# A change to a kernel

A Trainium2 kernel in raw Bass. Each change is traced through the code before it is run; then its result is given, and at the end why.

## The inputs

From the reference program:

~~~python
kernel_name = 'mk_adaln_d1_jaxref_r4_9f3fa3'
~~~

The reference program's inputs, by name, type and shape:

~~~text
L0_attn_x: float32 [1, 4096, 256]
L0_attn_mem: float32 [64, 256]
L0_attn_wq: float32 [256, 256]
L0_attn_wk: float32 [256, 256]
L0_attn_wv: float32 [256, 256]
L0_attn_wo: float32 [256, 256]
L0_attn_w1: float32 [1024, 256]
L0_attn_b1: float32 [1024]
L0_attn_w2: float32 [256, 1024]
L0_attn_b2: float32 [256]
L0_attn_lin1: float32 [256, 256]
L0_attn_lin2: float32 [256, 256]
L0_attn_alpha: float32 []
L0_attn_theta: float32 []
L0_ffn_wg: float32 [64, 256]
L0_ffn_shared_w1: float32 [1536, 256]
L0_ffn_shared_w2: float32 [256, 768]
L0_ffn_expert_w1: float32 [64, 1536, 256]
L0_ffn_expert_w2: float32 [64, 256, 768]
L0_c: float32 [1, 256]
L0_wmod: float32 [256, 1536]
~~~

## The kernel

This version passes the check below. Parts that the changes do not touch are left out, as marked.

~~~python
from contextlib import ExitStack
import concourse.bass as bass
from concourse import mybir
F32 = mybir.dt.float32
F32R = mybir.dt.float32r
BF16 = mybir.dt.bfloat16
I32 = mybir.dt.int32
U32 = mybir.dt.uint32
ALU = mybir.AluOpType
ACT = mybir.ActivationFunctionType
AX = mybir.AxisListType.X
P = 128
# ... lines 13 to 19 left out
TOKENS = 4096
TILES = TOKENS // P
CH = 512
TPC = CH // P
CHUNKS = TOKENS // CH
E = 64
TOPK = 8
FFN = 768
FC = FFN // P
CAP = 160
# ... lines 30 to 46 left out
def mm_split(nc, out, w, x, first, last):
    pairs = ((w[0], x[0]), (w[0], x[1]), (w[1], x[0]))
    for i, (a, b) in enumerate(pairs):
        ins = nc.tensor.matmul(out, a, b, start=first and i == 0, stop=last and i == 2, skip_group_check=True)
# ... lines 51 to 90 left out
def memory_stage(nc, T, buf, psum, S):
    with ExitStack() as ctx:
# ... lines 93 to 162 left out
        def bank(b, n=CH):
            return psum[b][:, 0:n]
        def mm(out, lhsT, rhs, first, last):
            return nc.tensor.matmul(out, lhsT, rhs, start=first, stop=last, skip_group_check=True)
# ... lines 167 to 176 left out
        def _(sp):
# ... lines 178 to 196 left out
            load_chunks(range(3, CHUNKS))
            sp.wait_ge(S("stats"), CHUNKS)
# ... lines 199 to 243 left out
        def _(pool):
# ... lines 245 to 292 left out
            def body(n, p, more):
# ... lines 294 to 304 left out
                if more:
# ... lines 306 to 333 left out
        def _(act):
# ... lines 335 to 360 left out
            def body(n, p, more):
# ... lines 362 to 399 left out
                if more:
# ... lines 401 to 432 left out
        def _(dve):
# ... lines 434 to 471 left out
            def deviations():
                dve.wait_ge(S("stats"), CHUNKS)
# ... lines 474 to 521 left out
            def body(n, p, mask, loads):
# ... lines 523 to 550 left out
                if not known(n, 1):
                    statistics(range(6, CHUNKS))
                    deviations()
                if loads is not None:
# ... lines 555 to 577 left out
                if loads is not None:
# ... lines 579 to 638 left out
        def _(pe):
# ... lines 640 to 674 left out
            def gradient(m, p, tail=False):
# ... lines 676 to 678 left out
                for j in range(4):
                    if j == 0:
                        pe.wait_ge(S("probT_lo" if tail else "v"), m + 1 if tail else n + 1)
                    elif j > 1 and not tail:
# ... lines 683 to 687 left out
                for j in range(4, 8):
                    if j < 6 and not tail:
# ... lines 690 to 703 left out
            def body(n, p, more):
# ... lines 705 to 752 left out
                if more:
# ... lines 754 to 790 left out
            gradient(LAST, 0, tail=True)
# ... lines 792 to 805 left out
def token_stage(nc, T, buf, psum, S):
    with ExitStack() as ctx:
# ... lines 808 to 815 left out
        s2T = split("s2T", [P, FC, D])
        before = sb("before", [P, P], BF16)
# ... lines 818 to 835 left out
        hm = sb("hm", [P, TPC, D])
# ... lines 837 to 858 left out
        def bank(b, n=CH):
            return psum[b][:, 0:n]
        def mm(out, lhsT, rhs, first, last):
            return nc.tensor.matmul(out, lhsT, rhs, start=first, stop=last, skip_group_check=True)
# ... lines 863 to 870 left out
        gT, sil, gTs = hidden, [hidden[:, FC + p, :] for p in range(2)], h2
        x2_last, hm_last = xT, swaT
        s2_raw = hidden[:, 0:FC // 2, :].rearrange("p j n -> p (j n)")
# ... lines 874 to 883 left out
        def _(sp):
# ... lines 885 to 889 left out
            def load_swaT(c):
                wait_past(sp, S("parts"), c)
                sp.dma_start(swaT[:], swaT_tiles[:, tiles(c), :]).then_inc(S("swaT_in"), 16)
            def load(c):
                wait_past(sp, S("x2"), c)
                sp.dma_start(x[:], x_rows[:, tiles(c), :]).then_inc(S("x_in"), 16)
            def store(c):
                sp.wait_ge(S("base"), 2 * c)
                sp.dma_start(out_rows[:, tiles(c - 1), :], base[:]).then_inc(S("base_out"), 16)
            load_xT(0)
            sp.dma_start(s1_raw, T["s1T"].rearrange("p k n -> p (k n)")).then_inc(S("s1_in"), 16)
            load_swaT(0)
            sp.dma_start(linT[:], T["linT"]).then_inc(S("lin_in"), 16)
            sp.dma_start(wgT[:], T["wgT"]).then_inc(S("wg_in"), 16)
            load(0)
            load_xT(1)
            sp.wait_ge(S("h2_low"), 4)
            sp.dma_start(s2_raw, T["s2T"].rearrange("p k n -> p (k n)")).then_inc(S("s2_in"), 16)
            load_xT(2)
            load_swaT(1)
            load(1)
            with sp.Fori(1, CHUNKS - 2) as c:
                load_xT(c + 2)
                load_swaT(c + 1)
                store(c)
                load(c + 1)
            load_swaT(CHUNKS - 1)
            store(CHUNKS - 2)
            load(CHUNKS - 1)
            store(CHUNKS - 1)
            sp.wait_ge(S("gT_low"), CHUNKS * FC)
            sp.dma_start(buf["early"][:, 0:DC * 2 * FFN], T["e1T"][0].rearrange("p k f -> p (k f)"))\
              .then_inc(S("w1_first"), 16)
            store(CHUNKS)
            sp.wait_ge(S("base_out"), 16 * CHUNKS)
            sp.wait_ge(S("w1_first"), 16)
        @block.gpsimd
        def _(pool):
            pool.memset(before[:], 1.0)
            pool.memset(every[:], 1.0)
            pool.memset(carry[:], 0.0).then_inc(S("set"), 1)
            pool.wait_ge(S("set"), 1)
            pool.affine_select(out=before[:], in_=before[:], compare_op=ALU.is_gt, fill=0.0, base=0,
                               pattern=[[1, P]], channel_multiplier=-1)
            pool.iota(slot_base[:], pattern=[[CAP, E]], base=1, channel_multiplier=0,
                      allow_small_or_imprecise_dtypes=True)
            pool.iota(token[:], pattern=[[P, TPC]], base=0, channel_multiplier=1).then_inc(S("route_const"), 1)
            def scatter(c):
                pool.wait_ge(S("index"), c)
                for t in range(TPC):
                    wait_apart(pool, S("row_part"), (c - 1) * TPC + t + 1, S("passed_pool"))
                    pool.tensor_copy(row[:, t % 2, :, D + 1:D + 2].bitcast(I32),
                                     token[:, t:t + 1].unsqueeze(1).to_broadcast([P, TOPK, 1])).then_inc(S("row"), 1)
                    wait_apart(pool, S("row"), (c - 1) * TPC + t + 1, S("passed_pool"))
                    for k in range(TOPK):
                        pool.indirect_dma_start(
                            out=T["slots"], out_offset=bass.IndirectOffsetOnAxis(ap=index[:, t, k:k + 1], axis=0),
                            in_=row[:, t % 2, k, :], in_offset=None,
                            bounds_check=last_slot, oob_is_err=False).then_inc(S(f"row_out{t % 2}"), 16)
                pool.tensor_scalar(token[:], token[:], float(CH), None, ALU.add).then_inc(S("token"), 1)
                pool.wait_ge(S("token"), c)
            last_slot = pool.to_reg(E * CAP - 1)
            scatter(1)
            with pool.Fori(2, CHUNKS + 1) as c:
                scatter(c)
            pool.wait_ge(S("row_out0"), CHUNKS * TPC // 2 * TOPK * 16)
            pool.wait_ge(S("row_out1"), CHUNKS * TPC // 2 * TOPK * 16)
        @block.scalar
        def _(act):
            def late(c):
                for g in range(2):
                    act.wait_ge(S("hT_mm"), 2 * c - 1 + g)
                    act.copy(hT[:, :, g * D:(g + 1) * D],
                             bank(g).rearrange("p (k t) -> p k t", k=DC)).then_inc(S("hT"), 1)
                act.wait_ge(S("hT"), 2 * c)
                act.copy(flat(hTs[0][:]), flat(hT[:])).then_inc(S("hT_high"), 1)
                act.wait_ge(S("lg"), c)
                act.activation(gate[:], lg[:], ACT.Exp).then_inc(S("gate_exp"), 1)
            def late_row(c, t, hm):
                act.wait_ge(S("w8"), (c - 1) * TPC + t + 1)
# ... lines 970 to 976 stand in the diff
                for j in range(FC):
                    act.wait_ge(S("sh_mm"), (c - 1) * 2 * FC + 2 * j + 1)
                    wait_past(act, S("gT"), (c - 1) * FC + max(j - 1, 0))
                    act.activation(sil[j % 2], bank(BANK_SH[2 * j]), ACT.Silu).then_inc(S("sil"), 1)
                    if j > 0:
                        high(j - 1)
# ... lines 983 to 988 stand in the diff
                act.wait_ge(S("xT_in"), 16 * (c + 1))
                wait_past(act, S("z_mm"), c * HC)
                act.copy(xTs[0][:], xT[:]).then_inc(S("xT_high"), 1)
            def body(c, after, more):
                for j in range(HC + 1):
                    if j < HC:
                        act.wait_ge(S("z_mm"), c * HC + j + 1)
                        wait_past(act, S("so_mm"), 2 * (c - 1))
                        act.activation(hidden[:, j, :], bank(BANK_Z[j]), ACT.Silu, bias=b1c[:, j:j + 1])\
                           .then_inc(S("h2"), 1)
                    if j > 0:
                        act.wait_ge(S("h2"), c * HC + j)
                        wait_past(act, S("om_mm"), 2 * c)
                        act.copy(h2[0][:, j - 1, :], hidden[:, j - 1, :]).then_inc(S("h2_high"), 1)
                if after:
                    late(c)
                if not after:
                    act.wait_ge(S("s1_in"), 16)
                    act.copy(flat(s1T[0][:]), s1_raw).then_inc(S("s1_high"), 1)
                if more:
                    x_high(c + 1)
                for g, (dst, banks) in enumerate(((g1, (5, 6)), (g2, (7, 0)))):
                    for m in range(DC):
                        act.wait_ge(S("lin_mm"), c * 4 + 2 * g + m + 1)
                        wait_past(act, S("mT_mm"), 2 * c)
                        if g == 1:
                            wait_past(act, S("base_out"), (c - 1) * 16)
# ... lines 1016 to 1022 stand in the diff
            act.copy(flat(s2T[0][:]), s2_raw).then_inc(S("s2_high"), 1)
            act.wait_ge(S("s2_low"), 1)
            body(1, True, True)
# ... lines 1026 to 1032 stand in the diff
            dve.wait_ge(S("route_const"), 1)
            def low(out, raw, high):
                return dve.tensor_tensor(out, raw, high.bitcast(F32), ALU.subtract)
            def x_low(c):
                dve.wait_ge(S("xT_high"), c + 1)
                low(xTs[1][:], xT[:], xTs[0][:]).then_inc(S("xT_low"), 1)
            def h2_low(c):
                for g in range(4):
                    dve.wait_ge(S("h2_high"), c * HC + 2 * g + 2)
                    part = slice(2 * g, 2 * g + 2)
                    low(flat(h2[1][:, part, :]), flat(hidden[:, part, :]), flat(h2[0][:, part, :]))\
                        .then_inc(S("h2_low"), 1)
            def route(c):
                lp = bank(2, TPC * E).rearrange("p (t e) -> p t e", t=TPC)
                dve.wait_ge(S("gate_mm"), c)
                dve.tensor_reduce(lmax[:], lp, AX, ALU.max).then_inc(S("lmax"), 1)
                dve.wait_ge(S("lmax"), c)
                dve.tensor_tensor(lg[:], lp, wide(lmax[:], E), ALU.subtract).then_inc(S("lg"), 1)
                dve.wait_ge(S("hT_high"), c)
                low(flat(hTs[1][:]), flat(hT[:]), flat(hTs[0][:])).then_inc(S("hT_low"), 1)
                dve.wait_ge(S("gate_exp"), c)
                dve.tensor_reduce(gsum[:], gate[:], AX, ALU.add).then_inc(S("gsum"), 1)
                dve.wait_ge(S("gsum"), c)
                dve.reciprocal(grec[:], gsum[:]).then_inc(S("grec"), 1)
                dve.wait_ge(S("grec"), c)
                dve.tensor_tensor(gate[:], gate[:], wide(grec[:], E), ALU.mult).then_inc(S("gate"), 1)
                wait_apart(dve, S("gate"), c, S("passed_dve"))
                for t in range(TPC):
                    ins = dve.max(top[:, t, :], gate[:, t, :])
                ins.then_inc(S("top"), 1)
                wait_apart(dve, S("top"), c, S("passed_dve"))
                for t in range(TPC):
                    dve.match_replace(out=rest[:, t, :], in_to_replace=top[:, t, :], in_values=gate[:, t, :],
                                      imm_value=-1.0)
                dve.tensor_reduce(wsum[:], top[:], AX, ALU.add).then_inc(S("rest"), 1)
                dve.wait_ge(S("rest"), c)
                dve.tensor_scalar(wsum[:], wsum[:], F32_EPS, None, ALU.max)
                dve.tensor_scalar(chosen_b[:], rest[:], 0.0, None, ALU.is_lt)
                dve.tensor_scalar(chosen[:], rest[:], 0.0, None, ALU.is_lt).then_inc(S("chosen"), 1)
                dve.wait_ge(S("chosen"), c)
                dve.reciprocal(wrec[:], wsum[:]).then_inc(S("wrec"), 1)
                dve.wait_ge(S("wrec"), c)
                dve.tensor_tensor(gate[:], gate[:], wide(wrec[:], E), ALU.mult).then_inc(S("weight"), 1)
            def slots_of(c):
                dve.wait_ge(S("rank_mm"), c)
                for t in range(TPC):
                    wait_past(dve, S("carry"), (c - 1) * TPC + t)
                    dve.tensor_tensor(rank[:, t, :], psum[1][:, D + t * E:D + (t + 1) * E], carry[:], ALU.add)\
                       .then_inc(S("rank"), 1)
                    dve.wait_ge(S("rank"), (c - 1) * TPC + t + 1)
                    dve.tensor_tensor(carry[:], carry[:], psum[1][:, t * E:(t + 1) * E], ALU.add)\
                       .then_inc(S("carry"), 1)
                dve.scalar_tensor_tensor(out=fits[:], in0=rank[:], scalar=float(CAP), in1=chosen[:],
                                         op0=ALU.is_lt, op1=ALU.mult)
                dve.tensor_tensor(slot[:], rank[:], slot_base[:].unsqueeze(1).to_broadcast([P, TPC, E]), ALU.add)\
                   .then_inc(S("fits"), 1)
                dve.wait_ge(S("fits"), c)
                dve.tensor_tensor(slot[:], slot[:], fits[:], ALU.mult).then_inc(S("slot"), 1)
                wait_apart(dve, S("slot"), c, S("passed_dve"))
                for t in range(TPC):
                    ins = dve.max(slot8[:, t, :], slot[:, t, :])
                ins.then_inc(S("slot8"), 1)
                dve.wait_ge(S("slot8"), c)
                dve.tensor_scalar(off[:], slot8[:], 1.0, float(OFF_LIST), ALU.is_lt, ALU.mult).then_inc(S("off"), 1)
                dve.wait_ge(S("off"), c)
                wait_past(dve, S("row_out0"), (c - 1) * 2 * TOPK * 16)
                wait_past(dve, S("row_out1"), (c - 1) * 2 * TOPK * 16)
                dve.scalar_tensor_tensor(out=index[:], in0=slot8[:], scalar=-1.0, in1=off[:], op0=ALU.add,
                                         op1=ALU.add).then_inc(S("index"), 1)
            def weights_of(c, t):
                if t == 0:
                    dve.wait_ge(S("weight"), c)
                    wait_past(dve, S("row_part"), (c - 1) * TPC)
                wait_past(dve, S("w8"), (c - 1) * TPC + t)
                for k in range(TOPK):
                    ins = dve.scalar_tensor_tensor(out=picked[:, k, :], in0=slot[:, t, :],
                                                   scalar=slot8[:, t, k:k + 1], in1=gate[:, t, :],
                                                   op0=ALU.is_equal, op1=ALU.mult, accum_out=w8[:, t, k:k + 1])
                ins.then_inc(S("w8"), 1)
            def merge(c):
# ... lines 1113 to 1118 left out
            def gT_low(c, j):
                dve.wait_ge(S("gT_high"), (c - 1) * FC + j + 1)
                low(gTs[1][:, j, :], gT[:, j, :], gTs[0][:, j, :]).then_inc(S("gT_low"), 1)
            def shared(c, weights):
                for j in range(FC):
                    if j in weights:
                        weights_of(c, j)
                    dve.wait_ge(S("sil"), (c - 1) * FC + j + 1)
                    dve.wait_ge(S("sh_mm"), (c - 1) * 2 * FC + 2 * j + 2)
                    wait_past(dve, S("so_mm"), (c - 1) * 2)
                    dve.tensor_tensor(gT[:, j, :], bank(BANK_SH[2 * j + 1]), sil[j % 2], ALU.mult)\
                       .then_inc(S("gT"), 1)
                    if j > 0:
                        gT_low(c, j - 1)
                gT_low(c, FC - 1)
            def base_rows(c, merges, x2):
                dve.wait_ge(S("merged"), merges)
                for g in range(2):
                    dve.wait_ge(S("so_mm"), 2 * c - 1 + g)
                    wait_past(dve, S("base_out"), (c - 1) * 16)
                    dve.tensor_tensor(base[:, 2 * g:2 * g + 2, :], bank(6 + g).rearrange("p (t d) -> p t d", t=2),
                                      mod[:, 5, :].unsqueeze(1).to_broadcast([P, 2, D]), ALU.mult)\
                       .then_inc(S("base_raw"), 1)
                    dve.wait_ge(S("base_raw"), 2 * c - 1 + g)
                    dve.tensor_tensor(base[:, 2 * g:2 * g + 2, :], base[:, 2 * g:2 * g + 2, :],
                                      x2[:, 2 * g:2 * g + 2, :], ALU.add).then_inc(S("base"), 1)
            def residual(c, x2, hm, last):
                dve.wait_ge(S("x_in"), 16 * (c + 1))
                for g in range(2):
                    dve.wait_ge(S("mT_mm"), 2 * c + g + 1)
                    if g == 0 and not last:
                        wait_past(dve, S("base"), 2 * c)
                    dve.tensor_tensor(x2[:, 2 * g:2 * g + 2, :], bank(2 + g).rearrange("p (t d) -> p t d", t=2),
                                      mod[:, 2, :].unsqueeze(1).to_broadcast([P, 2, D]), ALU.mult)\
                       .then_inc(S("x2_raw"), 1)
                dve.wait_ge(S("x2_raw"), 2 * c + 2)
                dve.tensor_tensor(x2[:], x2[:], x[:], ALU.add).then_inc(S("x2"), 1)
                dve.wait_ge(S("x2"), c + 1)
                for t in range(TPC):
                    ins = dve.bn_stats(stats[:, t, :], x2[:, t, :])
                ins.then_inc(S("stats"), 1)
                wait_apart(dve, S("stats"), c + 1, S("passed_dve"))
                for t in range(TPC):
                    ins = dve.bn_aggr(moments[:, t, :], stats[:, t, :])
                ins.then_inc(S("moments"), 1)
                dve.wait_ge(S("moments"), c + 1)
                inverse_sqrt(dve, S("rstd"), c, rstd[:], moments[:, :, 1], half[:])
                if not last:
                    wait_past(dve, S("hT_mm"), 2 * c)
                    wait_past(dve, S("row_part"), c * TPC)
                for t in range(TPC):
                    ins = dve.tensor_scalar(hm[:, t, :], x2[:, t, :], moments[:, t, 0:1], rstd[:, t:t + 1],
                                            ALU.subtract, ALU.mult)
                ins.then_inc(S("hn"), 1)
                dve.wait_ge(S("hn"), c + 1)
                dve.tensor_tensor(hm[:], hm[:], rows_of(mod[:, 4, :]), ALU.mult).then_inc(S("hscaled"), 1)
                dve.wait_ge(S("hscaled"), c + 1)
                dve.tensor_tensor(hm[:], hm[:], rows_of(mod[:, 3, :]), ALU.add).then_inc(S("hm"), 1)
            def body(c, after, more):
                h2_low(c)
                if after:
                    route(c)
                for m in range(DC):
                    dve.wait_ge(S("om_mm"), 2 * c + m + 1)
                    wait_past(dve, S("parts"), c)
                    dve.tensor_scalar(block_of(om, m), by_tile(bank(3 + m)), b2c[:, m:m + 1], None, ALU.add)\
                       .then_inc(S("om"), 1)
                if after:
                    slots_of(c)
                if after and more:
                    shared(c, range(TPC))
                elif after:
                    weights_of(c, 0)
                else:
                    dve.wait_ge(S("s1_high"), 1)
                    low(flat(s1T[1][:]), s1_raw, flat(s1T[0][:])).then_inc(S("s1_low"), 1)
                merge(c)
                if not after:
                    dve.wait_ge(S("s2_high"), 1)
                    low(flat(s2T[1][:]), s2_raw, flat(s2T[0][:])).then_inc(S("s2_low"), 1)
                if more:
                    x_low(c + 1)
                if more:
                    if after:
                        base_rows(c, c + 1, x2)
                    residual(c, x2, hm, False)
                else:
# ... lines 1206 to 1211 stand in the diff
            body(1, True, True)
# ... lines 1213 to 1219 stand in the diff
        @block.tensor
        def _(pe):
            def turn(out, src):
                return nc.tensor.transpose(out, src, ident[:])
            def turn_rows(c, hm):
                pe.wait_ge(S("hm"), c)
                for g in range(2):
                    for b in range(4):
                        k, t = b // 2, 2 * g + b % 2
                        ins = turn(psum[g][:, b * P:(b + 1) * P], hm[:, t, k * P:(k + 1) * P])
                    ins.then_inc(S("hT_mm"), 1)
            def gates(c):
                pe.wait_ge(S("hT"), 2 * c)
                for t in range(TPC):
                    for k in range(DC):
                        ins = mm(psum[2][:, t * E:(t + 1) * E], hT[:, k, t * P:(t + 1) * P], wgT[:, k, :],
                                 k == 0, k == DC - 1)
                ins.then_inc(S("gate_mm"), 1)
            def ranks(c):
                pe.wait_ge(S("chosen"), c)
# ... lines 1240 to 1246 stand in the diff
                        pe.wait_ge(S("x2_raw"), 2 * c + i + 1)
                    if i == 0:
                        pe.wait_ge(S("lg"), c)
                        pe.wait_ge(S("hT_low"), c)
                    if not tail:
                        if i == 1:
                            pe.wait_ge(S("om"), 2 * c + 2)
                        if i in (3, 4, 5, 6):
                            pe.wait_ge(S("gated"), 4 * c + i - 2)
                    if i == 7:
                        pe.wait_ge(S("carry"), c * TPC)
                    if i >= 8:
                        pe.wait_ge(S("gT"), (c - 1) * FC + (i - 8) // 2 + 1)
                    col = (FC + j if part == 0 else j) * P
                    for k in range(DC):
# ... lines 1262 to 1267 stand in the diff
                            if g == 0 and t == 0:
                                pe.wait_ge(S("gT_low"), (c - 1) * FC + max(k, 2) + 1)
                            ins = mm_split(nc, psum[6 + g][:, t * D:(t + 1) * D],
                                           cut(gTs, slice(None), k, slice((2 * g + t) * P, (2 * g + t + 1) * P)),
                                           cut(s2T, slice(None), k, slice(None)), k == 0, k == FC - 1)
                    ins.then_inc(S("so_mm"), 1)
            def gate_of_attention(c, m):
                for k in range(DC):
                    ins = mm(bank(5 + m), linT[:, 0, k, m * P:(m + 1) * P], block_of(swaT, k), k == 0, k == DC - 1)
                ins.then_inc(S("lin_mm"), 1)
            def body(c, after, last=False):
                pe.wait_ge(S("xT_low"), c + 1)
                for j in range(HC):
                    if j in (2, 3):
                        wait_past(pe, S("x2_raw"), 2 * c - 3 + j)
                    if j == 6 and after:
                        wait_past(pe, S("base_raw"), 2 * c - 2)
                    for k in range(DC):
                        ins = mm_split(nc, bank(BANK_Z[j]), cut(w1T, slice(None), k, slice(j * P, (j + 1) * P)),
                                       [block_of(a, k) for a in xTs], k == 0, k == DC - 1)
                    ins.then_inc(S("z_mm"), 1)
                if not after:
                    pe.wait_ge(S("lin_in"), 16)
                pe.wait_ge(S("swaT_in"), 16 * (c + 1))
                pe.wait_ge(S("h2"), c * HC + 6)
                gate_of_attention(c, 0)
                if after:
                    turn_rows(c, hm)
                pe.wait_ge(S("h2"), c * HC + 7)
                gate_of_attention(c, 1)
                if after:
                    gates(c)
                pe.wait_ge(S("h2"), c * HC + 5)
                for m in range(DC):
                    for k in range(HC):
                        if m == 0 and k % 2 == 0:
                            pe.wait_ge(S("h2_low"), c * 4 + k // 2 + 1)
                        ins = mm_split(nc, bank(3 + m), cut(w2T, slice(None), k, slice(m * P, (m + 1) * P)),
                                       cut(h2, slice(None), k, slice(None)), k == 0, k == HC - 1)
                    ins.then_inc(S("om_mm"), 1)
                if after:
                    ranks(c)
                for k in range(DC):
                    pe.wait_ge(S("om"), 2 * c + k + 1)
                    for m in range(DC):
                        ins = mm(bank((7, 0)[m]), linT[:, 1, k, m * P:(m + 1) * P], block_of(om, k), k == 0, k == DC - 1)
# ... lines 1314 to 1320 stand in the diff
                for g in range(2):
                    for b in range(4):
                        t, k = 2 * g + b // 2, b % 2
# ... lines 1324 to 1330 stand in the diff
            pe.wait_ge(S("s2_low"), 1)
            body(1, True)
# ... lines 1333 to 1342 stand in the diff
            return ctx.enter_context(nc.sbuf_tensor("c_" + name, shape, dt))
        mod, ident = buf["mod"], buf["ident"]
        w1 = [buf["early"][:, 0:DC * 2 * FFN].rearrange("p (k f) -> p k f", k=DC), sb("w1_1", [P, DC, 2 * FFN])]
        w2 = [sb(f"w2_{p}", [P, FC, D]) for p in range(2)]
        xa = [sb(f"xa{q}", [P, ROW]) for q in range(4)]
        xb = [sb(f"xb{q}", [CAP_B, ROW]) for q in range(4)]
        xT = [sb(f"xT{p}", [P, DC, CAP]) for p in range(2)]
        sil = sb("sil", [P, FC, CAP])
        gT = [sb(f"gT{p}", [P, FC, CAP]) for p in range(2)]
        yT = sb("yT", [P, DC, CAP])
        ya = sb("ya", [P, D])
        yb = sb("yb", [CAP_B, D])
        H = FC // 2
        Y_BANK = (5, 7)
        def mm(out, lhsT, rhs, first, last):
            return nc.tensor.matmul(out, lhsT, rhs, start=first, stop=last, skip_group_check=True)
        def experts(eng, step):
            for n in range(4):
                step(n, n, 1, n // 2 + 1)
            with eng.Fori(1, E // 4) as i:
                for q in range(4):
                    step(i * 4 + q, q, i + 1, i * 2 + q // 2 + 1)
        block = ctx.enter_context(nc.Block())
        @block.sync
        def _(sp):
            def load_w2(n, p):
                wait_past(sp, S("y_mm"), n - 1)
                sp.dma_start(w2[p][:], T["e2T"][bass.ds(n, 1)].rearrange("a p k f -> p (a k) f"))\
                  .then_inc(S(f"w2_in{p}"), 16)
            def step(n, q, rows_in, weights_in):
                p = q % 2
                wait_past(sp, S("added"), (n - 3) * 32)
                sp.dma_start(xa[q][:], T["slots"][bass.ds(n * CAP, P), :]).then_inc(S(f"x_in{q}"), 16)
                sp.dma_start(xb[q][:], T["slots"][bass.ds(n * CAP + P, CAP_B), :]).then_inc(S(f"x_in{q}"), 16)
                if not isinstance(n, int) or n >= 1:
                    wait_past(sp, S("h_mm"), (n - 1) * 4)
                    sp.dma_start(w1[p][:], T["e1T"][bass.ds(n, 1)].rearrange("a p k f -> p (a k) f"))\
                      .then_inc(S(f"w1_in{p}"), 16)
                if not isinstance(n, int) or n >= 1:
                    load_w2(n - 1, 1 - p)
            experts(sp, step)
            load_w2(E - 1, 1)
        @block.scalar
        def _(act):
            def y_cols(n):
                for m in range(DC):
                    act.wait_ge(S("y_mm"), n + 1)
                    wait_past(act, S("yR_mm"), n)
                    ins = act.copy(yT[:, m, :], psum[Y_BANK[m]][:, 0:CAP])
                ins.then_inc(S("yT"), 1)
            def step(n, q, rows_in, weights_in):
                p = q % 2
                act.wait_ge(S("xT_mm"), n + 1)
                wait_past(act, S("h_mm"), (n - 1) * 4)
                act.copy(flat(xT[p][:]), psum[0][:, 0:DC * CAP]).then_inc(S("xT"), 1)
                if not isinstance(n, int) or n >= 1:
                    y_cols(n - 1)
                for g in range(2):
                    act.wait_ge(S("h_mm"), 4 * n + 2 * g + 1)
                    wait_past(act, S("gT"), 2 * n - 1 + g)
                    act.activation(flat(sil[:, g * H:(g + 1) * H, :]), psum[1 + 2 * g][:, 0:H * CAP], ACT.Silu)\
                       .then_inc(S("sil"), 1)
            experts(act, step)
            y_cols(E - 1)
        @block.vector
        def _(dve):
            def y_rows(n, q):
                dve.wait_ge(S("yR_mm"), n + 1)
                wait_past(dve, S("added"), n * 32)
                dve.scalar_tensor_tensor(out=ya[:], in0=psum[6][:, 0:D], scalar=xa[q][:, D:D + 1], in1=mod[:, 5, :],
                                         op0=ALU.mult, op1=ALU.mult)
                dve.scalar_tensor_tensor(out=yb[:], in0=psum[6][0:CAP_B, D:2 * D], scalar=xb[q][:, D:D + 1],
                                         in1=mod[0:CAP_B, 5, :], op0=ALU.mult, op1=ALU.mult).then_inc(S("y"), 1)
            def step(n, q, rows_in, weights_in):
                p = q % 2
                for g in range(2):
                    dve.wait_ge(S("sil"), 2 * n + g + 1)
                    dve.wait_ge(S("h_mm"), 4 * n + 2 * g + 2)
                    wait_past(dve, S("y_mm"), n - 1)
                    dve.tensor_tensor(flat(gT[p][:, g * H:(g + 1) * H, :]), psum[2 + 2 * g][:, 0:H * CAP],
                                      flat(sil[:, g * H:(g + 1) * H, :]), ALU.mult).then_inc(S("gT"), 1)
# ... lines 1424 to 1441 left out
        def _(pe):
# ... lines 1443 to 1450 left out
            def up(n, p, weights_in):
                wait_past(pe, S(f"w1_in{p}"), (weights_in - (1 - p)) * 16)
                pe.wait_ge(S("xT"), n + 1)
                for g in range(2):
                    for part in range(2):
                        wait_past(pe, S("sil" if part == 0 else "gT"), 2 * n - 1 + g)
                        for j in range(H):
                            col = ((FC if part == 0 else 0) + g * H + j) * P
# ... lines 1459 to 1462 left out
            def down(n, p, weights_in):
                pe.wait_ge(S(f"w2_in{p}"), weights_in * 16)
                wait_past(pe, S("yT"), n)
                for g in range(2):
                    pe.wait_ge(S("gT"), 2 * n + g + 1)
                    for m in range(DC):
                        for k in range(g * H, (g + 1) * H):
                            ins = mm(psum[Y_BANK[m]][:, 0:CAP], w2[p][:, k, m * P:(m + 1) * P], gT[p][:, k, :],
                                     k == 0, k == FC - 1)
# ... lines 1472 to 1479 left out
            def step(n, q, rows_in, weights_in):
                p = q % 2
                late = not isinstance(n, int) or n >= 1
                turn_x(n, q, rows_in)
                if late:
                    down(n - 1, 1 - p, weights_in - (1 - p))
                up(n, p, weights_in)
                if late:
# ... lines 1488 to 1503 left out
def kernel(**inputs):
# ... lines 1505 to 1513 left out
    arrays = {
# ... lines 1515 to 1533 left out
        "e2T": np.ascontiguousarray(e2.reshape(E, D, FC, P).transpose(0, 3, 2, 1)),
# ... lines 1535 to 1541 left out
    T["xT"] = nc.dram_tensor("xT_tiles", (TOKENS, D), F32, kind="Internal").ap()
    T["swaT"] = nc.dram_tensor("swaT_tiles", (TOKENS, D), F32, kind="Internal").ap()
# ... lines 1544 to 1547 left out
~~~

## The check

Each version is built for the chip and then run in the instruction-level simulator with its race detector on. The run must end, and the outputs must be finite and agree with the reference within bounds. A version can fail by a data race, a semaphore race, a deadlock, NaN or inf, wrong values, a read of memory that it has not written, or a refusal by the build. The simulator fills memory that was never written with NaN and refuses most reads of bytes that still belong to an earlier tile.

## Change 1, to the kernel above

~~~diff
--- before.py
+++ after.py
@@ -970,7 +970,7 @@
                 wait_past(act, S(f"row_out{t % 2}"), ((c - 1) * 2 + t // 2) * TOPK * 16)
                 act.copy(row[:, t % 2, :, 0:D], hm[:, t, :].unsqueeze(1).to_broadcast([P, TOPK, D]))
                 act.copy(row[:, t % 2, :, D:D + 1], w8[:, t, :].unsqueeze(2)).then_inc(S("row_part"), 1)
-            def late_shared(c, hm):
+            def late_shared(c, hm, before_rows=None):
                 def high(j):
                     act.wait_ge(S("gT"), (c - 1) * FC + j + 1)
                     act.copy(gTs[0][:, j, :], gT[:, j, :]).then_inc(S("gT_high"), 1)
@@ -983,6 +983,8 @@
                     if j in (0, 2):
                         late_row(c, j // 2, hm)
                 high(FC - 1)
+                if before_rows is not None:
+                    late(before_rows)
                 late_row(c, 2, hm)
                 late_row(c, 3, hm)
             def x_high(c):
@@ -1016,7 +1018,7 @@
                         act.activation(block_of(dst, m), by_tile(bank(banks[m])), ACT.Sigmoid)\
                            .then_inc(S("gated"), 1)
                 if after:
-                    late_shared(c, hm)
+                    late_shared(c, hm, None if more else CHUNKS)
             x_high(0)
             body(0, False, True)
             act.wait_ge(S("s2_in"), 16)
@@ -1026,7 +1028,6 @@
             with act.Fori(2, CHUNKS - 1) as c:
                 body(c, True, True)
             body(CHUNKS - 1, True, False)
-            late(CHUNKS)
             late_shared(CHUNKS, hm_last)
         @block.vector
         def _(dve):
@@ -1206,6 +1207,7 @@
                     weights_of(c, 1)
                     residual(c, x2_last, hm_last, True)
                     shared(c, (2, 3))
+                    route(CHUNKS)
                     base_rows(c, c + 1, x2)
             x_low(0)
             body(0, False, True)
@@ -1213,7 +1215,6 @@
             with dve.Fori(2, CHUNKS - 1) as c:
                 body(c, True, True)
             body(CHUNKS - 1, True, False)
-            route(CHUNKS)
             slots_of(CHUNKS)
             shared(CHUNKS, range(TPC))
             base_rows(CHUNKS, CHUNKS, x2_last)
@@ -1240,7 +1241,7 @@
                 flat = chosen_b[:].rearrange("p t e -> p (t e)")
                 mm(psum[1][:, 0:TPC * E], every[:], flat, True, True)
                 mm(psum[1][:, D:D + TPC * E], before[:], flat, True, True).then_inc(S("rank_mm"), 1)
-            def shared(c, tail, last=False):
+            def shared_up(c, tail, last=False):
                 for i in range(2 * FC):
                     j, part = i // 2, i % 2
                     if last and i < 2:
@@ -1262,6 +1263,7 @@
                         ins = mm_split(nc, bank(BANK_SH[i]), cut(s1T, slice(None), k, slice(col, col + P)),
                                        cut(hTs, slice(None), k, slice(None)), k == 0, k == DC - 1)
                     ins.then_inc(S("sh_mm"), 1)
+            def shared_down(c):
                 for g in range(2):
                     for t in range(2):
                         for k in range(FC):
@@ -1314,7 +1316,8 @@
                         if k == DC - 1:
                             ins.then_inc(S("lin_mm"), 1)
                 if after and not last:
-                    shared(c, False)
+                    shared_up(c, False)
+                    shared_down(c)
                 if last:
                     pe.wait_ge(S("lg"), c)
                 pe.wait_ge(S("merged"), c + 1)
@@ -1324,7 +1327,11 @@
                         ins = turn(psum[2 + g][:, b * P:(b + 1) * P], g1[:, t, k * P:(k + 1) * P])
                     ins.then_inc(S("mT_mm"), 1)
                 if last:
-                    shared(c, False, last=True)
+                    shared_up(c, False, last=True)
+                    pe.wait_ge(S("gT"), (c - 1) * FC + 5)
+                    turn_rows(c + 1, hm_last)
+                    gates(c + 1)
+                    shared_down(c)
             body(0, False)
             pe.wait_ge(S("wg_in"), 16)
             pe.wait_ge(S("s1_low"), 1)
@@ -1333,10 +1340,9 @@
             with pe.Fori(2, CHUNKS - 1) as c:
                 body(c, True)
             body(CHUNKS - 1, True, last=True)
-            turn_rows(CHUNKS, hm_last)
-            gates(CHUNKS)
             ranks(CHUNKS)
-            shared(CHUNKS, True)
+            shared_up(CHUNKS, True)
+            shared_down(CHUNKS)
 def expert_stage(nc, T, buf, psum, S):
     with ExitStack() as ctx:
         def sb(name, shape, dt=F32):
~~~

### Trace

1. The hunks in order.
 - ACT `late_shared` gains `before_rows`.
 - `late(before_rows)` goes between `high(FC - 1)` and `late_row(c, 2, hm)`. It touches banks 0 and 1, hT, hTs[0], lg and gate.
 - The last body passes CHUNKS = 8, and the separate `late(CHUNKS)` goes.
 - DVE `route(CHUNKS)` moves into the last body, between `shared(c, (2, 3))` and `base_rows(c, c + 1, x2)`. It touches bank 2, gate, top, rest and chosen.
 - PE `shared` splits into `shared_up` (BANK_SH banks, sh_mm) and `shared_down` (banks 6 and 7, so_mm).
 - The last PE body runs shared_up(7), a wait gT >= 41, turn_rows(8), gates(8), shared_down(7).
 - The tail is then ranks(8), shared_up(8, True), shared_down(8).

2. The BANK_SH table is left out, but the printed waits show the banks. For i = 0 and 1 the last body waits x2_raw, whose reads are `bank(2 + g)`, so these are banks 2 and 3. i = 3..6 wait gated 4c+1..4c+4, whose banks are 5, 6, 7, 0. i = 7 waits carry, whose reads are in psum[1]. i >= 8 waits the gT of j = 0 or 1, a reuse of banks eight places back. The table is consistent with 2,3,4,5,6,7,0,1,2,3,4,5.

3. Does turn_rows(8) overwrite banks still in use? It writes banks 0 and 1, which held i = 6 and 7, that is j = 3. gates(8) writes bank 2, which held i = 8, the even half of j = 4. The new wait is `(c - 1) * FC + 5` = 41, the increment for j = 4. That DVE product itself waited on sil for j = 4, so the ACT read of bank 2 is also finished. Banks 0, 1 and 2 are free; closed.

4. Does late(8) overwrite hTs[0] under shared_up(7)? ACT waits hT_mm >= 15 and 16. Those come from transposes issued after i = 11 of shared_up(7). The Trainium skill on TensorE says matmuls start and complete in program order, so the readers of hTs are done. hTs[1] is written by DVE after hT_high >= 8, which follows. hT itself was last read by gates(7), earlier on PE.

5. Does the new order deadlock? residual(7) on DVE waits mT_mm 15 and 16, given before shared_up(7). It gives hm = 8. shared(7,(2,3)) gets sh_mm and sil from PE and ACT. ACT's late_row(7,0) and (7,1) need w8 25 and 26, given by weights_of(7,0) and (7,1) before residual. PE passes gT 41 and hm 8, and writes banks 0 and 1. ACT late(8) copies hT up to 16, and PE gates(8) gives gate_mm 8. DVE route(8) gives lg 8, ACT gives gate_exp 8, and DVE finishes route. late_row(7,2) and (7,3) need w8 27 and 28, given by shared(7) before route. They release the pool scatters that slots_of(8) later needs through row_out. gT_low 42 comes at the end of shared(7), so shared_down(7) can run and base_rows(7) gets so_mm 13 and 14. No cycle.

6. Is gate of chunk 7 overwritten too soon? ACT's Exp for chunk 8 waits lg >= 8, an increment made by DVE after weights_of(7,3), the last reader, whose w8 increment precedes it. slot and slot8 are changed only by slots_of(8), after that. late_row(7,2) reads w8, and weights_of(8,0) waits row_part >= 28. late_row(7,3) reads hm, while chunk 8 lives in hm_last. These close.

7. Does shared_down(7) clash on banks 6 and 7? Its first group waits `max(k, 2) + 1` = gT_low 39, so j = 2, which held banks 6 and 7, is consumed. Closed.

8. The next writer of banks 6 and 7 is shared_up(8, True), at i = 4 and i = 5. The previous readers are base_rows(7): `bank(6 + g)` on DVE, after so_mm 13 and 14, with increments base_raw 13 and 14. What makes PE wait for those reads?

9. In the code before the change, DVE ran base_rows(7) and then route(8). shared(8, True) at i = 0 has `pe.wait_ge(S("lg"), c)` with c = 8, and gates(8) and ranks(8) also follow route(8) steps. lg = 8 was incremented behind base_rows(7), whose base_raw reads had been waited for by DVE itself (`dve.wait_ge(S("base_raw"), 2 * c - 1 + g)`). So the bank 6 and 7 reads were ordered before i = 4.

10. After the change, DVE order is shared(7), route(8), base_rows(7). The PE waits between shared_down(7) and i = 4 are: ranks(8), chosen >= 8; i = 0, lg >= 8 and hT_low >= 8; i = 1, 3 and 4, nothing, because `if not tail` skips om and gated. lg, hT_low and chosen are all incremented inside route(8), before base_rows(7). carry >= 32 stands at i = 7, after banks 6 and 7 have been written; it would imply base_rows(7), but comes too late. The base_raw wait in body sits under `j == 6 and after` and runs for 2c - 2 = 12 at c = 7; there is no body(8).

11. Could an indirect chain close it? shared_up(8) has all its wait lines printed: x2_raw (last only), lg, hT_low, carry and gT. ACT late_shared(8) is released by sh_mm and does not hold PE before i = 8. So PE at i = 4 (first mm_split, start=True) writes all 512 columns of bank 6 while `dve.tensor_tensor(base..., bank(6 + 0)...)` of chunk 7 may still be reading, and i = 5 does the same to bank 7. DVE has wrec, the gate multiply and the base operations to run; PE has ranks and four groups. In likely timing DVE is first, but no semaphore says so. The Trainium skill on PSUM requires a guard by bank and quadrant; a clash there is an error and bad reads.

12. Remaining places: store(7) waits base >= 14, still produced by base_rows(7); slots_of(8) follows it on DVE; ranks(8) writes psum[1] after chosen 8, with ACT's read of bank 1 finished through hT 16. These are ordered.

13. Weighing: the split, the gT 41 wait and the new ACT order hold, and no cycle appears. The move of route(8) ahead of base_rows(7) drops the implied order from base_raw 13 and 14 to the PE writes of banks 6 and 7 in shared_up(8). The forecast is a race report on PSUM bank 6 or 7, between DVE reads for chunk 7 and PE writes for chunk 8.

Verdict before the run: it fails with a data race (chance of passing: 6 in 100).

### Result

The version failed with a data race.

~~~text
PsumBankConflict: PSUM bank conflict (core 0): PE WRITE(bank6) and the earlier DVE READ(bank6) both use PSUM bank 6, partitions 0-31, and nothing orders them: the earlier instruction is DVE instruction #2256 and engine PE is only synchronized with DVE instructions through #2253.
Prior Instruction I-4818 : DVE TensorTensor wait:S[b_base_out]>=96 out=[dt.float32@b_g2_set:[[1024, 128], [1, 512]]] in=[dt.float32@bank6_set:[[512, 128], [1, 512]], dt.float32@mod_set+1280:[[1536, 128], [0, 2], [1, 256]]] op=AluOpType.mult  update:S[b_base_raw]++1
Current Instruction I-6109 :  PE Matmult out=[dt.float32@bank6_set:[[512, 128], [1, 512]]] in=[dt.float32r@b_hT_high_set:[[1024, 128], [1, 512]], dt.float32r@b_s1T_high_set+1024:[[3072, 128], [1, 128]]] start_tensor_calc=True stop_tensor_calc=False tile_size=(128, 128) tile_position=(0, 0) 
~~~

## Trying a fix

Steps 8 to 11 found this fault: I-4818 is `base_rows(7)` reading bank 6 (its `base_out` wait is 96 = 6 * 16), and I-6109 is the `start=True` write at i = 4 of `shared_up(8, True)`. A repair can make PE wait for `base_raw` 13 before bank 6 and 14 before bank 7.

~~~diff
--- before.py
+++ after.py
@@ -1255,4 +1255,6 @@
                         if i in (3, 4, 5, 6):
                             pe.wait_ge(S("gated"), 4 * c + i - 2)
+                    if tail and i in (4, 5):
+                        pe.wait_ge(S("base_raw"), 2 * c + i - 7)
                     if i == 7:
                         pe.wait_ge(S("carry"), c * TPC)
~~~

With c = 8 the waits are 13 at i = 4 and 14 at i = 5, the counts of the two chunk 7 reads. `base_rows(7)` needs `so_mm` 14, which PE issues earlier, and `base_out` 96 from `store(6)`, so no cycle appears. Counts 15 and 16 come only after `shared_down(8)`. Other tail banks stay ordered by `lg`, `gT`, `gT_low`, `hT` and `carry`. A buffer shared in left-out lines is the remaining risk, judged small. Chance of passing: 90 in 100.

The patched version passed the check.

The pass confirms the tail's order and shows no second fault or deadlock in the simulator; the patched version was not run on a chip. It cures the fault: each bank waits only for its own chunk 7 read, giving up no part of the change. The forecast's "Counts 15 and 16 come only after `shared_down(8)`" is wrong for 15: it needs `so_mm` 15, from that block's first group.

## Why change 1 failed

Before the change, `base_rows(7)` preceded `route(8)` and DVE waited on its own `base_raw`, so lg 8 implied that both reads were done.

The deciding rule, in the message and in the Trainium skill's PSUM page, is that two engines on one bank and quadrant must be ordered. The page says the hardware does not arbitrate: an overlap raises an error and mostly corrupts reads. A chip is therefore exposed, though whether the timing would overlap was not run.

The trace in hindsight. The forecast in the trace was right; steps 8 to 10 decided it. One statement is false in step 4: "hT itself was last read by gates(7)". DVE also reads it in `low(flat(hTs[1][:]), flat(hT[:]), flat(hTs[0][:]))`, which nothing places before gates(7). PE's hT_low 7 wait at i = 0 of shared_up(7) precedes turn_rows(8) and closes that reuse. Step 9 is also wrong to say that gates(8) follows steps of route(8): gates(8) waits only for hT 16, and route(8) begins by waiting for the gate_mm 8 that gates(8) gives. The order through lg 8 and chosen 8 does not depend on it. Step 2 inferred a bank table that was left out; the message confirms bank 6 for a tail matmul. The pass of the patched version supports the no-deadlock finding in step 5. Step 11's "In likely timing DVE is first" is a guess, not run on a chip.

To carry over. When a block that signals another engine is moved ahead of a block that accesses PSUM or a shared buffer, check whether the signal also stood for the completion of those accesses, and find the wait that still orders the other engine's next conflicting access to each bank or buffer.
